# A change to a kernel

A Trainium2 kernel in raw Bass. Each change is traced through the code before it is run; then its result is given, and at the end why.

## The inputs

From the reference program:

~~~python
kernel_name = 'mk_gps_d1_gnn_r8_f2d083'
~~~

The reference program's inputs, by name, type and shape:

~~~text
x: float32 [6250, 256]
src: int32 [100000]
dst: int32 [100000]
edge_type_4: int32 [100000]
L0_gnn_edge_emb: float32 [4, 256]
L0_gnn_Wq: float32 [256, 256]
L0_gnn_bq: float32 [256]
L0_gnn_Wk: float32 [256, 256]
L0_gnn_bk: float32 [256]
L0_gnn_Wv: float32 [256, 256]
L0_gnn_bv: float32 [256]
L0_gnn_Ws: float32 [256, 256]
L0_gnn_bs: float32 [256]
L0_mix_w_qkv: float32 [256, 768]
L0_mix_b_qkv: float32 [768]
L0_mix_norm_g: float32 [256]
L0_mix_norm_b: float32 [256]
L0_mix_w_fc1: float32 [256, 768]
L0_mix_b_fc1: float32 [768]
L0_mix_w_fc2: float32 [768, 256]
L0_mix_b_fc2: float32 [256]
L0_ffn_Wr: float32 [256, 8]
L0_ffn_br: float32 [8]
L0_ffn_W1: float32 [8, 256, 256]
L0_ffn_b1: float32 [8, 256]
L0_ffn_g1: float32 [8, 256]
L0_ffn_be1: float32 [8, 256]
L0_ffn_m1: float32 [8, 256]
L0_ffn_v1: float32 [8, 256]
L0_ffn_W2: float32 [8, 256, 256]
L0_ffn_b2: float32 [8, 256]
L0_ffn_g2: float32 [8, 256]
L0_ffn_be2: float32 [8, 256]
L0_ffn_m2: float32 [8, 256]
L0_ffn_v2: float32 [8, 256]
L0_ffn_Wo: float32 [8, 256, 256]
L0_ffn_bo: float32 [8, 256]
~~~

## The kernel

This version passes the check below. Parts that the changes do not touch are left out, as marked.

~~~python
from contextlib import ExitStack
import concourse.bass as bass
from concourse import mybir
ALU = mybir.AluOpType
ACT = mybir.ActivationFunctionType
AX_X = mybir.AxisListType.X
F32 = mybir.dt.float32
BF16 = mybir.dt.bfloat16
I32 = mybir.dt.int32
U32 = mybir.dt.uint32
P = 128
BIG_NEG = -1.0e30
FAR = 1 << 20
def ds(start, size):
    return bass.ds(start, size)
def gps_layer_kernel(nc, x, src, dst, etype, edge_emb, Wq, bq, Wk, bk, Wv, bv, Ws, bs,
                     w_qkv, b_qkv, norm_g, norm_b, w_fc1, b_fc1, w_fc2, b_fc2,
                     Wr, br, W1, b1, g1, be1, m1, v1, W2, b2, g2, be2, m2, v2, Wo, bo, out):
    N, D = x.shape
    E = src.shape[0]
    NTYPE = edge_emb.shape[0]
    H, C = 4, 64
    NW = -(-N // P)
    TAIL = N - (NW - 1) * P
    ET = -(-E // P)
    G = 8
    NS = -(-(ET + NW) // G) * G
    NB = -(-NS // P)
    NSP = NB * P
    NGR = NS // G
    AC = D + H
# ... lines 32 to 40 left out
    TG = 4
    NG = (NW - 1) // TG
    NM = MH // P
# ... lines 44 to 49 stand in the diff
    def reuse(g, ring):
        return g + (1 + CREDIT - ring)
    srcS = nc.dram_tensor("edges_src", [(ET + 1) * P], I32, kind="Internal").ap()
# ... lines 53 to 57 left out
    relD = nc.dram_tensor("rel_rows", [NSP, P], BF16, kind="Internal").ap()
# ... lines 59 to 63 left out
    with ExitStack() as ctx:
        def sb(name, shape, dt):
            return ctx.enter_context(nc.sbuf_tensor(name, shape, dt))
        sems = {}
        def sem(name):
            if name not in sems:
                sems[name] = ctx.enter_context(nc.semaphore(name))
            return sems[name]
        nodes = sb("nodes", [P, NW * AC], F32)
        rows = sb("rows", [P, 16 * NSP + 8], F32)
        alpha = sb("alpha", [P, NSP * H], F32)
        srcC = sb("srcC", [P, NSP], U32)
        relC = sb("relC", [P, NSP], F32)
        relR = sb("relR", [P, NSP], F32)
        absR = sb("absR", [P, NSP], F32)
        work = sb("work", [P, 9280], F32)
        wrow = sb("wrow", [1, NSP], U32)
# ... lines 81 to 89 left out
        iota_f = sb("iota_f", [P, P], F32)
# ... lines 91 to 99 left out
        ps = ctx.enter_context(nc.psum_tensor("ps", [P, 8 * 512], F32))
        def bank(i, a=0, b=512):
            return ps[:, 512 * i + a:512 * i + b]
# ... lines 103 to 150 left out
        tcol_u = tiny[:, 48:56].bitcast(U32)
# ... lines 152 to 156 left out
        kS = [work[:, 2048 + 256 * k:2048 + 256 * (k + 1)] for k in range(2)]
        vsS = [work[:, 2560 + 512 * k:2560 + 512 * (k + 1)] for k in range(2)]
        mkv = [work[:, 3584 + 512 * k:3584 + 512 * (k + 1)] for k in range(2)]
# ... lines 160 to 172 stand in the diff
        bwR = rows[:, 2 * RW:3 * RW]
        penR = rows[:, 3 * RW:4 * RW]
# ... lines 175 to 180 stand in the diff
        def slot_n(i):
            return nodes[:, i * NSP:(i + 1) * NSP]
        def cut(t, at, n):
# ... lines 184 to 187 left out
        m_s = [cut(rows, W4 * (4 + b), W4) for b in range(2)]
        m_x1 = cut(rows, W4 * 6, W4)
# ... lines 190 to 229 left out
            def link(ins):
                state[0] += 1
                ins.then_inc(sem(name), 1)
                eng.wait_ge(sem(name), state[0])
# ... lines 234 to 236 left out
        def _(sp):
            sp.dma_start(o_this, dst[0:E - 1].rearrange("(a b) -> a b", b=OC)).then_inc(sem("order_in"), 16)
            sp.dma_start(o_next, dst[1:E].rearrange("(a b) -> a b", b=OC)).then_inc(sem("order_in"), 16)
            sp.dma_start(srcS[0:E].rearrange("(a b) -> a b", a=160), src.rearrange("(a b) -> a b", a=160)).then_inc(sem("edges"), 16)
            sp.dma_start(dstS[0:E].rearrange("(a b) -> a b", a=160), dst.rearrange("(a b) -> a b", a=160)).then_inc(sem("edges"), 16)
            sp.wait_ge(sem("pads_set"), 1)
            one = lambda t, a, b: t[a:b].rearrange("(a b) -> a b", a=1)
            sp.dma_start(one(srcS, E, (ET + 1) * P), iota8_i[0:1, 0:(ET + 1) * P - E]).then_inc(sem("edges"), 16)
            sp.dma_start(one(dstS, E, ET * P), iota8_i[0:1, 256:256 + ET * P - E]).then_inc(sem("edges"), 16)
            sp.dma_start(one(dstS, ET * P, (ET + 1) * P), iota8_i[0:1, 384:384 + P]).then_inc(sem("edges"), 16)
# ... lines 247 to 255 left out
            sp.dma_start(nodes[0:TAIL, (NW - 1) * D:NW * D], x[(NW - 1) * P:N, :]).then_inc(sem("x_in"), 16)
# ... lines 257 to 280 left out
            sp.dma_start(xnD.rearrange("(t p) d -> p t d", p=P), nodes[:, 0:NW * D].rearrange("p (t d) -> p t d", d=D)).then_inc(sem("xn_out"), 16)
            sp.wait_ge(sem("xn_out"), 16)
            sp.sem_inc(sem("xn_stored"), 1)
            sp.sem_inc(sem("stored"), CREDIT)
            def store(t, k):
                sp.wait_ge(sem("qk_sb"), done(t))
                sp.dma_start(kD[ds(t * P, P), :], kS[k]).then_inc(sem("proj_out"), 16)
                sp.wait_ge(sem("vs_sb"), done(t))
                sp.dma_start(vD[ds(t * P, P), :], vsS[k][:, 0:D]).then_inc(sem("proj_out"), 16)
                sp.dma_start(sD[ds(t * P, P), :], vsS[k][:, D:2 * D]).then_inc(sem("proj_out"), 16)
                sp.wait_ge(sem("proj_out"), t * 48 + 48)
                sp.sem_inc(sem("stored"), 1)
# ... lines 293 to 302 left out
            def rel_load(j, b):
                sp.wait_ge(sem("oh_made"), reuse(j, 2))
                sp.dma_start(relq[b], relD[ds(j * G, G), :].rearrange("(a g) e -> a (g e)", a=1).partition_broadcast(P)).then_inc(sem(f"relq_in{b}"), 16)
            def tiles(t, g, n):
                return t[ds(g * (TG * P), n * P), :].rearrange("(t p) d -> p t d", p=P)
            def mix_load(g, b, n):
                for t, o in ((xnD, m_xn[b]), (sD, m_s[b])):
# ... lines 310 to 313 left out
                    sp.dma_start(m_x[b][0:TAIL, 0:D], x[(NW - 1) * P:N, :]).then_inc(sem(f"mix_rows{b}"), 16)
            def mix_store(g, n):
                sp.wait_ge(sem("m_out"), done(g))
                sp.dma_start(tiles(resD, g, n), m_x1[:, 0:n * D].rearrange("p (t d) -> p t d", d=D)).then_inc(sem("res_out"), 16)
                sp.wait_ge(sem("res_out"), g * 16 + 16)
                sp.sem_inc(sem("res_stored"), 1)
            def pass1(g, b, n, nxt):
                for p in range(PIECES):
                    rel_load(g * PIECES + p, p % 2)
                    if p == 0 and nxt:
                        if nxt == 1:
                            sp.wait_ge(sem("m_x_zero"), 1)
                        sp.wait_ge(sem("m_out"), reuse(g + 1, 2))
                        mix_load(g + 1, 1 - b, nxt)
                mix_store(g, n)
            sp.sem_inc(sem("res_stored"), CREDIT)
            sp.wait_ge(sem("rel_out"), 16)
            sp.wait_ge(sem("att_used"), 1)
            mix_load(0, 0, TG)
            with sp.Fori(0, NG // 2 - 1) as it:
                for b in range(2):
                    pass1(it * 2 + b, b, TG, TG)
            pass1(NG - 2, 0, TG, TG)
            pass1(NG - 1, 1, TG, 1)
            pass1(NG, 0, 1, 0)
            sp.wait_ge(sem("ex_cols"), 1)
            for i, w in enumerate((W1, W2, Wo)):
                sp.dma_start(rows[:, NE * NF * D * i:NE * NF * D * (i + 1)].rearrange("p (e n) -> p e n", n=D), w.rearrange("e (k p) n -> p (e k) n", p=P)).then_inc(sem("exp_in"), 16)
            sp.dma_start(e_bo, bo).then_inc(sem("exp_in"), 16)
            sp.dma_start(e_wr, Wr.rearrange("(k p) n -> p k n", p=P)).then_inc(sem("exp_in"), 16)
            sp.dma_start(e_br, br.rearrange("(a n) -> a n", a=1).partition_broadcast(P)).then_inc(sem("exp_in"), 16)
# ... lines 345 to 349 left out
            def out_store(g, b, n):
# ... lines 351 to 353 left out
                else:
                    sp.dma_start(out[(NW - 1) * P:N, :], f_y[b][0:TAIL, 0:D]).then_inc(sem("out_sent"), 16)
# ... lines 356 to 362 stand in the diff
                if later:
                    sp.wait_ge(sem("y_init"), done(g))
                    res_load(g + 2, b, later)
                out_store(g, b, n)
            with sp.Fori(0, NG // 2 - 1) as it:
                for b in range(2):
                    experts(it * 2 + b, b, TG, TG)
            experts(NG - 2, 0, TG, 1)
            experts(NG - 1, 1, TG, 0)
            experts(NG, 0, 1, 0)
            sp.wait_ge(sem("out_sent"), 16 * (NG + 1))
        @block.gpsimd
        def _(pool):
            pool.iota(iota_s, pattern=[[1, NSP]], base=0, channel_multiplier=0, allow_small_or_imprecise_dtypes=True).then_inc(sem("iotas"), 1)
            pool.iota(iota_f[:, :], pattern=[[1, P]], base=0, channel_multiplier=0, allow_small_or_imprecise_dtypes=True).then_inc(sem("iotas"), 1)
            pool.iota(iota_p[:, :], pattern=[[0, 1]], base=0, channel_multiplier=1, allow_small_or_imprecise_dtypes=True).then_inc(sem("iotas"), 1)
            pool.iota(icol[:, 0:NB], pattern=[[P, NB]], base=0, channel_multiplier=1, allow_small_or_imprecise_dtypes=True).then_inc(sem("iotas"), 1)
            pool.memset(ident[:, :], 0.0).then_inc(sem("ident"), 1)
            pool.wait_ge(sem("ident"), 1)
            pool.affine_select(out=ident[:, :], in_=ident[:, :], compare_op=ALU.not_equal, fill=1.0,
                               base=0, pattern=[[-1, P]], channel_multiplier=1).then_inc(sem("ident"), 1)
            pool.memset(ones[:, :], 1.0).then_inc(sem("iotas"), 1)
            pool.wait_ge(sem("edges"), 80)
            pool.iota(iota8_i, pattern=[[1, NK], [0, G]], base=0, channel_multiplier=0).then_inc(sem("iotas"), 1)
# ... lines 387 to 391 left out
            def moved(ins):
# ... lines 393 to 395 left out
                pool.sem_inc(sem("sort_seen"), 1)
# ... lines 397 to 418 left out
            _, unsorted = nc.values_load_multi_w_load_instructions(o_flag, engines=(pool.engine,), min_val=0, max_val=1)
# ... lines 420 to 468 left out
            pool.sem_inc(sem("edges_sorted"), 1)
            pool.wait_ge(sem("steps"), 1)
            for b in range(NB):
                for t, o in ((srcS, sg_i), (dstS, dg_i)):
# ... lines 473 to 494 stand in the diff
            act.sem_inc(sem("a_in"), CREDIT)
            act.sem_inc(sem("r4T_sb"), CREDIT)
            act.sem_inc(sem("xT_sb"), CREDIT)
# ... lines 498 to 501 left out
            def front(t, k):
                act.wait_ge(sem("xT_ps"), reuse(t, 2))
                act.activation(xs[k], nodes[:, ds(t * D, D)], ACT.Copy)
                act.activation(r4s[k], r4[:, ds(t * NTYPE, NTYPE)], ACT.Copy).then_inc(sem("a_in"), 1)
                act.wait_ge(sem("r4T_ps"), done(t))
                act.activation(r4T[k], bank(k, 0, P)[0:NTYPE, :], ACT.Copy).then_inc(sem("r4T_sb"), 1)
                act.wait_ge(sem("xT_ps"), done(t))
                act.wait_ge(sem("gram_ps"), reuse(t, 2))
                act.activation(xT[k], bank(2 + k), ACT.Copy).then_inc(sem("xT_sb"), 1)
# ... lines 511 to 514 left out
            act.sem_inc(sem("m_T_sb"), CREDIT)
            act.sem_inc(sem("m_std"), CREDIT)
            act.sem_inc(sem("gelu"), CREDIT)
            act.wait_ge(sem("a_neg"), 1)
            for i in range(2):
                act.activation(a_sm[:, i * C:(i + 1) * C], a_sm[:, i * C:(i + 1) * C], ACT.Exp, bias=a_v[1][:, i:i + 1],
                               scale=1.0 / C ** 0.5, accum_out=a_v[2][:, i:i + 1]).then_inc(sem("a_exp"), 1)
            def mix(g, p, n):
                if p == 0:
                    act.wait_ge(sem("m_T_ps"), done(g))
                    for i in range(NF):
                        ins = act.activation(m_T[:, i * TG * P:i * TG * P + n * P], bank(4 + i, 0, n * P), ACT.Copy)
                    ins.then_inc(sem("m_T_sb"), 1)
                if p == 1:
                    act.wait_ge(sem("m_var"), done(g))
                    act.activation(m_rs[:, 0:n], m_rs[:, 0:n], ACT.Sqrt).then_inc(sem("m_std"), 1)
                if p in (4, 5):
                    for i in range(NM // 2):
                        m = NM // 2 * (p - 4) + i
                        act.wait_ge(sem("fc1_ps"), done(g * NM + m))
                        act.activation(m_gT[:, m * TG * P:m * TG * P + n * P], bank(4 + m % 2, 0, n * P), ACT.Gelu,
                                       bias=m_col[:, 2 * NF + m:2 * NF + m + 1]).then_inc(sem("gelu"), 1)
            def pass1(g, n):
                for p in range(PIECES):
                    mix(g, p, n)
            with act.Fori(0, NG // 2) as it:
                for b in range(2):
                    pass1(it * 2 + b, TG)
            pass1(NG, 1)
            act.wait_ge(sem("shifted"), 1)
# ... lines 545 to 556 stand in the diff
            for l in range(2):
                ins = act.activation(e_sc[l], e_sc[l], ACT.Sqrt)
            ins.then_inc(sem("e_std"), 1)
            def first_part(g, b, n, q):
# ... lines 561 to 571 left out
                if q == 5:
                    act.wait_ge(sem("f_wT_ps"), done(g))
                    act.activation(f_wT[:, 0:n * P], bank(6, 0, n * P)[0:NE, :], ACT.Copy).then_inc(sem("f_wT_sb"), 1)
            def layer(l, u, e, n):
                s_ps, s_sb, o = (("l1_ps", "h1_sb", f_h1), ("l2_ps", "h2_sb", f_h2))[l]
                for m in range(NF):
# ... lines 578 to 580 left out
                    if m == 0 and l == 1:
                        act.wait_ge(sem("l3_ps"), reuse(u, 2))
# ... lines 583 to 601 left out
        def _(pe):
            for s in ("r4T_ps", "es_ps", "xT_ps", "qk_ps", "vs_ps", "mkv_ps", "gram_ps", "hist_ps", "qg_ps", "agg_ps", "m_T_ps", "x1_ps", "m_hT_ps", "fc1_ps",
                      "fc2_ps", "f_T_ps", "lg_ps", "f_wT_ps", "bo_ps", "l1_ps", "l2_ps", "l3_ps"):
                pe.sem_inc(sem(s), CREDIT)
# ... lines 606 to 623 left out
            turn(relR, 0).then_inc(sem("rel_ps"), 1)
# ... lines 625 to 627 left out
            pe.matmul(bank(4, 0, NK), loh[0][:, 0:P], koh[0][:, 0:NK], start=False, stop=False, skip_group_check=True).then_inc(sem("hist_zero"), 1)
            with pe.Fori(0, HT // (2 * G)) as it:
                for b in range(2):
                    c = it * 2 + b
                    pe.wait_ge(sem("oneh"), done(c))
# ... lines 633 to 643 left out
            def front(t, k):
                pe.wait_ge(sem("a_in"), done(t))
                pe.wait_ge(sem("xp_made"), reuse(t, 2))
# ... lines 647 to 649 left out
                pe.wait_ge(sem("xp_made"), done(t))
                pe.wait_ge(sem("xT_sb"), reuse(t, 2))
# ... lines 652 to 654 left out
            def project(t, k, n):
                pe.wait_ge(sem("xT_sb"), done(t))
                for s_ps, s_sb, bk_, lhs, w in (("mkv_ps", "mkv_sb", 6, 0, w_mix[:, :, D:3 * D]),
                                                ("qk_ps", "qk_sb", 4, 2, w_gnn[:, :, 0:2 * D]),
                                                ("vs_ps", "vs_sb", 5, 2, w_gnn[:, :, 2 * D:4 * D])):
                    pe.wait_ge(sem(s_sb), reuse(t, 1))
# ... lines 661 to 663 left out
                pe.wait_ge(sem("mkv_sb"), done(t))
# ... lines 665 to 695 left out
            pe.wait_ge(sem("qk_sb"), done(NW - 1))
            pe.wait_ge(sem("vs_sb"), done(NW - 1))
            def mix(g, b, p, n):
                if p == 0:
                    pe.wait_ge(sem(f"mix_rows{b}"), (g - b) * 24 + 48)
                    pe.wait_ge(sem("gelu"), done(g * NM - 1))
                    for t in range(n):
                        for i in range(NF):
                            last = pe.transpose(bank(4 + i, t * P, (t + 1) * P), m_xn[b][:, t * D + i * P:t * D + (i + 1) * P], ident[:, :])
                    last.then_inc(sem("m_T_ps"), 1)
                if p == 1:
                    pe.wait_ge(sem("m_T_sb"), done(g))
                    pe.wait_ge(sem("m_out"), reuse(g, 1))
                    for t in range(n):
                        for i in range(NF):
                            last = pe.matmul(bank(6 + t // 2, t % 2 * D, (t % 2 + 1) * D), m_T[:, i * TG * P + t * P:i * TG * P + (t + 1) * P], w_qf[:, i, :], start=(i == 0), stop=(i == 1))
                    last.then_inc(sem("x1_ps"), 1)
                if p == 3:
                    pe.wait_ge(sem("m_z"), done(g))
                    for t in range(n):
                        for i in range(NF):
                            last = pe.transpose(bank(4 + i, t * P, (t + 1) * P), m_xn[b][:, t * D + i * P:t * D + (i + 1) * P], ident[:, :])
                    last.then_inc(sem("m_hT_ps"), 1)
                if p in (4, 5):
                    pe.wait_ge(sem("m_hT_sb"), done(g))
                    for k in range(NM // 2):
                        m = NM // 2 * (p - 4) + k
                        if m >= 2:
                            pe.wait_ge(sem("gelu"), done(g * NM + (m - 2)))
                        for i in range(NF):
                            last = pe.matmul(bank(4 + m % 2, 0, n * P), w_f1[:, i, m * P:(m + 1) * P], m_hT[:, i * TG * P:i * TG * P + n * P], start=(i == 0), stop=(i == 1))
                        last.then_inc(sem("fc1_ps"), 1)
                if p in (6, 7):
                    pe.wait_ge(sem("gelu"), done(g * NM + (NM - 1)))
                    last = None
                    for t in range(2 * (p - 6), min(n, 2 * (p - 6) + 2)):
                        for m in range(NM):
                            last = pe.matmul(bank(6 + t // 2, t % 2 * D, (t % 2 + 1) * D), m_gT[:, m * TG * P + t * P:m * TG * P + (t + 1) * P], w_f2[:, m, :], start=(m == 0), stop=(m == NM - 1))
                    if p == 7 and last is not None or n == 1 and p == 6:
                        last.then_inc(sem("fc2_ps"), 1)
            def edges(j, b):
                _, win = nc.values_load_multi_w_load_instructions(wrow[0:1, ds(j * G, G)], engines=(pe.engine,), min_val=0, max_val=NW - 1)
                pe.wait_ge(sem("oh_made"), done(j))
                for h in range(2):
                    pe.wait_ge(sem("prod_made"), reuse(j * 2 + h, 2))
                    for g in range(4):
                        s = 4 * h + g
                        last = pe.matmul(ps[:, 1024 * h + 256 * g:1024 * h + 256 * (g + 1)], oh[b][:, s * P:(s + 1) * P],
                                         nodes[:, ds(win[s] * D, D)], start=True, stop=True)
                    last.then_inc(sem("qg_ps"), 1)
# ... lines 746 to 757 stand in the diff
                for b in range(NB):
                    last = pe.transpose(ps[:, 1024 * h + b * P:1024 * h + (b + 1) * P], al[:, h, b * P:(b + 1) * P], ident[:, :])
                last.then_inc(sem("row_turn"), 1)
            pe.wait_ge(sem("ends_made"), 1)
            for i in range(4):
                for b in range(NB):
                    last = pe.transpose(ps[0:H, 1024 * i + b * P:1024 * i + (b + 1) * P], ends[i][:, b * H:(b + 1) * H], ident[:, :])
            last.then_inc(sem("ends_turn"), 1)
            pe.wait_ge(sem("carry_made"), 1)
            for i in range(2):
                for b in range(NB):
                    last = pe.transpose(bank(i, b * H, (b + 1) * H), carry[i][:, b * P:(b + 1) * P], ident[0:H, 0:H])
# ... lines 770 to 772 left out
            for h in range(H):
                for b in range(NB):
                    n = h * NB + b
# ... lines 776 to 790 stand in the diff
            last.then_inc(sem("par_turn"), 1)
            def first_part(g, b, n, q):
                if q == 2:
                    pe.wait_ge(sem("f_z_made"), done(g))
                    pe.wait_ge(sem("y_init"), reuse(g, 1))
# ... lines 796 to 815 left out
            def layer(l, u, e, b, n):
# ... lines 817 to 819 left out
                for m in range(NF):
                    pe.wait_ge(sem(s_sb), reuse(u * NF + m, 2))
# ... lines 822 to 824 left out
            def last_layer(u, e, n):
                pe.wait_ge(sem("h2_sb"), done(u * NF + (NF - 1)))
                pe.wait_ge(sem("y_made"), reuse(u, 1))
# ... lines 828 to 845 left out
            with pe.Fori(0, NG // 2 - 1) as it:
                for b in range(2):
                    experts(it * 2 + b, b, TG, TG)
            experts(NG - 2, 0, TG, TG)
            experts(NG - 1, 1, TG, 1)
# ... lines 851 to 857 stand in the diff
            def link(ins):
                link_n[0] += 1
                ins.then_inc(sem("link"), 1)
                dve.wait_ge(sem("link"), link_n[0])
# ... lines 862 to 864 left out
            dve.memset(nodes[:, (NW - 1) * D:NW * D], 0.0).then_inc(sem("x_pad_set"), 1)
# ... lines 866 to 870 left out
            dve.tensor_reduce(o_sum[0:OR, :], o_gt, AX_X, ALU.add).then_inc(sem("order_seen"), 1)
# ... lines 872 to 891 left out
            for h in range(2):
                dve.tensor_tensor(cmp[0:1, h * w2:(h + 1) * w2], iota_s[0:1, h * w2:(h + 1) * w2], bank(1 + h, 0, w2)[0:1, :], ALU.subtract).then_inc(sem("t_row"), 1)
            dve.wait_ge(sem("t_row"), 2)
            link(dve.tensor_scalar(wrow[:, :], cmp[0:1, :], float(NW - 1), None, ALU.min))
            dve.sem_inc(sem("tcol_sb"), 1)
# ... lines 897 to 901 left out
            dve.scalar_tensor_tensor(out=key_f, in0=key_f, scalar=float(NTYPE), in1=hy_i, op0=ALU.mult, op1=ALU.add).then_inc(sem("hist_rows"), 1)
# ... lines 903 to 911 left out
            dve.tensor_copy(keyC, ps[:, 6 * 512:6 * 512 + HT]).then_inc(sem("hist_cols"), 1)
# ... lines 913 to 915 left out
            dve.tensor_copy(srcC[:, :], ps[:, 1024:1024 + NSP]).then_inc(sem("srcC_made"), 1)
            dve.wait_ge(sem("srcC_made"), 1)
            dve.tensor_copy(relB, relR[:, :]).then_inc(sem("relB_made"), 1)
# ... lines 919 to 923 left out
            dve.sem_inc(sem("hist_z"), 1)
            dve.wait_ge(sem("hist_zero"), 1)
            with dve.Fori(0, HT // (2 * G)) as it:
                for b in range(2):
                    c = it * 2 + b
                    dve.wait_ge(sem("hist_ps"), reuse(c, 2))
# ... lines 930 to 932 left out
                    ins.then_inc(sem("oneh"), 1)
            dve.wait_ge(sem("x_in"), 80)
            with dve.Fori(0, NW) as t:
                dve.bn_stats(stats[:, ds(t * 6, 6)], nodes[:, ds(t * D, D)]).then_inc(sem("bn"), 1)
# ... lines 937 to 943 left out
            with dve.Fori(0, NW) as t:
                dve.tensor_scalar(nodes[:, ds(t * D, D)], nodes[:, ds(t * D, D)], mv[:, ds(t * 2, 1)], rstd[:, ds(t, 1)],
                                  ALU.subtract, ALU.mult).then_inc(sem("xn_made"), 1)
# ... lines 947 to 952 left out
            dve.tensor_tensor(r4v, r4v, count.unsqueeze(2).broadcast_to([P, NW, NTYPE]), ALU.mult).then_inc(sem("r4_made"), 1)
# ... lines 954 to 956 left out
            def front(t, k):
                dve.wait_ge(sem("es_ps"), done(t))
                dve.tensor_tensor(xp[k], bank(k, P, P + D), xs[k], ALU.add).then_inc(sem("xp_made"), 1)
            def evacuate(t, k):
                dve.wait_ge(sem("mkv_ps"), done(t))
                dve.wait_ge(sem("gram_ps"), reuse(t, 2))
                dve.tensor_tensor(mkv[k], bank(6), b_mix[:, D:3 * D], ALU.add).then_inc(sem("mkv_sb"), 1)
                dve.wait_ge(sem("qk_ps"), done(t))
                dve.tensor_tensor(nodes[:, ds(t * D, D)], bank(4, 0, D), b_gnn[:, 0:D], ALU.add)
                dve.wait_ge(sem("stored"), reuse(t, 2))
                dve.tensor_tensor(kS[k], bank(4, D, 2 * D), b_gnn[:, D:2 * D], ALU.add).then_inc(sem("qk_sb"), 1)
                dve.wait_ge(sem("vs_ps"), done(t))
                dve.tensor_tensor(vsS[k], bank(5), b_gnn[:, 2 * D:4 * D], ALU.add).then_inc(sem("vs_sb"), 1)
# ... lines 970 to 987 left out
            dve.tensor_scalar(a_v[1], a_v[0], -1.0 / C ** 0.5, None, ALU.mult).then_inc(sem("a_neg"), 1)
# ... lines 989 to 1006 left out
            dve.sem_inc(sem("att_used"), 1)
            def chained(name, base):
                state = [0]
                def add(ins):
                    state[0] += 1
                    ins.then_inc(sem(name), 1)
                    dve.wait_ge(sem(name), base + state[0])
                return add, state
            def halves(t, n):
                return [(t[:, c * 2 * D:min(n, 2 * c + 2) * D], c, (min(n, 2 * c + 2) - 2 * c) * D) for c in range(-(-n // 2))]
            def mix(g, b, p, n, go):
                three = lambda t: t[:, 0:n * D].rearrange("p (t d) -> p t d", d=D)
                brow = lambda a: b_mix[:, a * D:(a + 1) * D].unsqueeze(1).broadcast_to([P, n, D])
                if p == 1:
                    dve.wait_ge(sem("x1_ps"), done(g))
                    dve.wait_ge(sem("res_stored"), reuse(g, 1))
                    go(dve.tensor_tensor(m_x1[:, 0:n * D], ps[:, 6 * 512:6 * 512 + n * D], m_xn[b][:, 0:n * D], ALU.add))
                    go(dve.tensor_tensor(three(m_x1), three(m_x1), brow(0), ALU.add))
                    for t in range(n):
                        ins = dve.bn_stats(m_st[:, t * 6:(t + 1) * 6], m_x1[:, t * D:(t + 1) * D])
                    go(ins)
                    dve.memset(spare[:, 1:2], 0.0)
                    for t in range(n):
                        ins = dve.bn_aggr(m_mv[:, t * 2:(t + 1) * 2], m_st[:, t * 6:(t + 1) * 6])
                    go(ins)
                    dve.tensor_scalar(m_rs[:, 0:n], m_mv[:, 0:2 * n].rearrange("p (t c) -> p c t", c=2)[:, 1, :], EPS, None, ALU.add).then_inc(sem("m_var"), 1)
                if p == 2:
                    dve.wait_ge(sem("m_std"), done(g))
                    go(dve.reciprocal(m_rs[:, 0:n], m_rs[:, 0:n]))
                    for t in range(n):
                        ins = dve.tensor_scalar(m_xn[b][:, t * D:(t + 1) * D], m_x1[:, t * D:(t + 1) * D], m_mv[:, 2 * t:2 * t + 1], m_rs[:, t:t + 1], ALU.subtract, ALU.mult)
                    ins.then_inc(sem("m_z"), 1)
                    dve.wait_ge(sem(f"mix_rows{b}"), (g - b) * 24 + 48)
                    go(dve.tensor_tensor(m_s[b][:, 0:n * D], m_s[b][:, 0:n * D], m_x[b][:, 0:n * D], ALU.add))
                if p == 3:
                    dve.wait_ge(sem("m_hT_ps"), done(g))
                    for i in range(NF):
                        ins = dve.tensor_scalar(m_hT[:, i * TG * P:i * TG * P + n * P], bank(4 + i, 0, n * P), m_col[:, i:i + 1], m_col[:, NF + i:NF + i + 1], ALU.mult, ALU.add)
                    ins.then_inc(sem("m_hT_sb"), 1)
                if p == 4:
                    go(dve.tensor_tensor(m_s[b][:, 0:n * D], m_s[b][:, 0:n * D], m_x1[:, 0:n * D], ALU.add))
                if p == 5:
                    go(dve.tensor_tensor(three(m_s[b]), three(m_s[b]), brow(1), ALU.add))
# ... lines 1050 to 1076 stand in the diff
            pass1(NG - 2, 0, TG)
            dve.memset(m_x[0][:, 0:D], 0.0).then_inc(sem("m_x_zero"), 1)
            pass1(NG - 1, 1, TG)
            pass1(NG, 0, 1)
            dve.memset(alpha[:, NGR * G * H:NSP * H], 0.0).then_inc(sem("alpha_pad"), 1)
            dve.wait_ge(sem("res_out"), 16 * (NG + 1))
            link(dve.tensor_scalar(slot_n(10), relR[:, :], 0.0, None, ALU.is_lt))
            link(dve.scalar_tensor_tensor(out=slot_n(10), in0=relR[:, :], scalar=float(P - 1), in1=slot_n(10), op0=ALU.is_gt, op1=ALU.add))
            link(dve.tensor_scalar(slot_n(10), slot_n(10), BIG_NEG, None, ALU.mult))
            inv = slot_n(10)
            fresh = slot_n(11)
            ab = absR[:, :].rearrange("p (b e) -> p b e", b=NB)
# ... lines 1089 to 1091 left out
            link(dve.tensor_scalar(penR.rearrange("p (h x) -> p h x", h=H), fresh.unsqueeze(1).broadcast_to([P, H, NSP]), BIG_NEG, None, ALU.mult))
# ... lines 1093 to 1111 left out
            dve.tensor_copy(ev[3], ab[:, :, P - 1:P].broadcast_to([P, NB, H])).then_inc(sem("ends_made"), 1)
# ... lines 1113 to 1130 left out
            dve.tensor_tensor(carry[0][:, 1:NSP], fsc[:, 0:Z], cont[:, 1:NSP], ALU.add)
            dve.tensor_tensor(carry[1][:, 0:Z], bsc[:, 1:NSP], cont[:, 1:NSP], ALU.add).then_inc(sem("carry_made"), 1)
            dve.wait_ge(sem("carry_turn"), 1)
            for i, e in ((0, 0), (1, P - 1)):
                link(dve.tensor_tensor(av[:, :, :, e], sv[i], bank(i, 0, NB * H).rearrange("p (b h) -> p b h", b=NB), ALU.max))
            dve.sem_inc(sem("carry_in"), 1)
            scans()
            link(dve.tensor_tensor(fwR, fwR, bwR, ALU.max))
            for i, e in ((0, 0), (1, P - 1)):
# ... lines 1140 to 1172 stand in the diff
                ins = dve.tensor_scalar(e_sc[l], e_par[l][:, 64:80], 0.001, None, ALU.add)
            ins.then_inc(sem("e_var"), 1)
            dve.wait_ge(sem("e_std"), 1)
            for l in range(2):
                pg, pb, pbe, pm = [e_par[l][:, 16 * i:16 * (i + 1)] for i in range(4)]
                link(dve.reciprocal(e_sc[l], e_sc[l]))
                link(dve.tensor_tensor(e_sc[l], e_sc[l], pg, ALU.mult))
                link(dve.tensor_tensor(e_sh[l], pb, pm, ALU.subtract))
                link(dve.tensor_tensor(e_sh[l], e_sh[l], e_sc[l], ALU.mult))
                link(dve.tensor_tensor(e_sh[l], e_sh[l], pbe, ALU.add))
            dve.sem_inc(sem("e_ready"), 1)
            def first_part(g, b, m, n, q, go):
# ... lines 1185 to 1187 left out
                if q == 0:
                    go(dve.tensor_scalar(f_rc[:, 0:n * H].rearrange("p (t h) -> p t h", h=H), av[:, :, D:AC], 1e-16, None, ALU.add))
                    go(dve.reciprocal(f_rc[:, 0:n * H], f_rc[:, 0:n * H]))
                    dve.wait_ge(sem("y_stored"), reuse(g, 2))
# ... lines 1192 to 1209 left out
                if q == 3:
# ... lines 1211 to 1213 left out
                    dve.tensor_tensor(l3, l3, f_m[:, 0:n].unsqueeze(2).broadcast_to([P, n, NE]), ALU.subtract).then_inc(sem("f_sub"), 1)
                if q == 4:
# ... lines 1216 to 1218 left out
                    dve.tensor_tensor(f_w[b][:, 0:n * NE].rearrange("p (t e) -> p t e", e=NE), l3, f_m[:, 0:n].unsqueeze(2).broadcast_to([P, n, NE]), ALU.mult).then_inc(sem("f_w_made"), 1)
                if q == 6:
                    dve.wait_ge(sem("bo_ps"), done(g))
                    dve.tensor_tensor(y[:, 0:n * D], ps[:, 6 * 512:6 * 512 + n * D], y[:, 0:n * D], ALU.add).then_inc(sem("y_init"), 1)
            def experts(g, b, m, n, nxt):
                go, state = chained("fchain", (g + 1) * 11)
# ... lines 1225 to 1236 left out
            go, _ = chained("fchain", 0)
# ... lines 1238 to 1269 left out
~~~

## The check

Each version is built for the chip and then run in the instruction-level simulator with its race detector on. The run must end, and the outputs must be finite and agree with the reference within bounds. A version can fail by a data race, a semaphore race, a deadlock, NaN or inf, wrong values, a read of memory that it has not written, or a refusal by the build. The simulator fills memory that was never written with NaN and refuses most reads of bytes that still belong to an earlier tile. The race detector takes semaphore waits and drains, with what follows from them, as order. Queue order serves between TensorE's matmuls and transposes, except in the row-tile case below; on another engine it does not order a compute instruction's write after an earlier compute instruction's read, whatever the distance. It also counts as data races, when nothing orders them, two engines on one PSUM bank and 32-partition quadrant, reads included; two matmuls from different row tiles of one tiling mode into one bank and quadrant; and two Pool instructions in which different Q7 cores both read or both write the same 16 partitions, the cores being counted from each operand's start partition. A wait on an engine's compute instruction covers its earlier compute instructions. Most reads of SBUF or PSUM bytes last written under another tensor's name are refused, padding included.

## Change 1, to the kernel above

~~~diff
--- before.py
+++ after.py
@@ -44,6 +44,9 @@
     NF = D // P
     PIECES = NGR // (NG + 1)
     assert NW == NG * TG + 1 and NG % 2 == 0 and PIECES * (NG + 1) == NGR and PIECES == 8 and NE == 8
+    HG = G // 2
+    NHF = 2 * NGR
+    KV = 4
     CREDIT = 2
     def done(g):
         return g + (1 + CREDIT)
@@ -160,13 +163,12 @@
         r4s = [work[:, 4608 + 4 * k:4608 + 4 * (k + 1)] for k in range(2)]
         r4T = [work[0:NTYPE, 4616 + 128 * k:4616 + 128 * (k + 1)] for k in range(2)]
         gramS = work[:, 4900:4900 + 256]
-        kv = [work[:, G * AC * b:G * AC * (b + 1)] for b in range(2)]
+        kv = [work[:, HG * AC * b:HG * AC * (b + 1)].rearrange("p (g a) -> p g a", a=AC) for b in range(KV)]
         oh = [work[:, 2 * G * AC + G * P * b:2 * G * AC + G * P * (b + 1)] for b in range(2)]
-        prod = work[:, 2 * G * AC + 2 * G * P:2 * G * AC + 2 * G * P + G * D]
-        relq = [work[:, 2 * G * AC + 2 * G * P + G * D + G * P // 2 * b:
-                     2 * G * AC + 2 * G * P + G * D + G * P // 2 * (b + 1)].bitcast(BF16) for b in range(2)]
+        relq = [work[:, 2 * G * AC + 2 * G * P + G * P // 2 * b:2 * G * AC + 2 * G * P + G * P // 2 * (b + 1)].bitcast(BF16) for b in range(2)]
+        ohh = [work[:, 2 * G * AC + HG * P * b:2 * G * AC + HG * P * (b + 1)] for b in range(4)]
         idx = [tiny[:, 128 + G * b:128 + G * (b + 1)].bitcast(U32) for b in range(2)]
-        assert 2 * G * AC + 2 * G * P + G * D + G * P <= 9280
+        assert 2 * G * AC + 3 * G * P <= 9280
         RW = H * NSP
         atR = rows[:, 0:RW]
         fwR = rows[:, RW:2 * RW]
@@ -175,6 +177,11 @@
         penN = rows[:, 3 * RW + 1:4 * RW + 1]
         ends = [ends_all[:, i * NB * H:(i + 1) * NB * H] for i in range(4)]
         saved = [ends_all[:, (4 + i) * NB * H:(5 + i) * NB * H] for i in range(2)]
+        base_w = absR[0:1, 0:NSP // HG].bitcast(U32)
+        base_f = absR[0:1, NSP // 2:NSP // 2 + NSP // HG]
+        slot_w = relR[0:1, :].bitcast(U32)
+        zeros = absR[:, NSP - AC // 2:NSP].bitcast(BF16)
+        assert NSP // 2 + NSP // HG <= NSP - AC // 2
         def line(i):
             return nodes[0:H, i * NSP:(i + 1) * NSP]
         carry = [line(8), line(9)]
@@ -356,7 +363,7 @@
                 sp.wait_ge(sem("out_sent"), g * 16 + 16)
                 sp.sem_inc(sem("y_stored"), 1)
             sp.sem_inc(sem("y_stored"), CREDIT)
-            sp.wait_ge(sem("acc_made"), done(NGR * G - 1))
+            sp.wait_ge(sem("acc_made"), done(NHF - 1))
             res_load(0, 0, TG)
             res_load(1, 1, TG)
             def experts(g, b, n, later):
@@ -473,22 +480,26 @@
                     pool.indirect_dma_start(out=o[:, b * P:(b + 1) * P], out_offset=None, in_=t.rearrange("(t e) -> t e", e=P),
                                             in_offset=bass.IndirectOffsetOnAxis(ap=tcol_u[:, b:b + 1], axis=0)).then_inc(sem("rows_in"), 16)
             def gather(j, b, m, table):
+                pool.wait_ge(sem("kv_used"), j * 2 + 1)
                 pool.tensor_copy(idx[b], srcC[:, ds(m * G, G)]).then_inc(sem("idx_made"), 1)
                 pool.wait_ge(sem("idx_made"), j + 1)
                 pool.sem_inc(sem("gathers_begun"), 1)
-                for g in range(G):
-                    pool.indirect_dma_start(out=kv[b][:, g * AC:g * AC + D], out_offset=None, in_=table,
-                                            in_offset=bass.IndirectOffsetOnAxis(ap=idx[b][:, g:g + 1], axis=0)).then_inc(sem(f"kv_in{b}"), 16)
+                for h in range(2):
+                    if h:
+                        pool.wait_ge(sem("kv_used"), j * 2 + (h + 1))
+                        pool.sem_inc(sem("gathers_begun"), 1)
+                    for g in range(HG):
+                        pool.indirect_dma_start(out=kv[2 * b + h][:, g, 0:D], out_offset=None, in_=table,
+                                                in_offset=bass.IndirectOffsetOnAxis(ap=idx[b][:, HG * h + g:HG * h + g + 1], axis=0)).then_inc(sem(f"kv_in{2 * b + h}"), 16)
+            pool.sem_inc(sem("kv_used"), KV)
             pool.wait_ge(sem("proj_out"), NW * 48)
             pool.wait_ge(sem("srcC_made"), 1)
             pool.wait_ge(sem("att_used"), 1)
             with pool.Fori(0, NGR // 2) as it:
                 for b in range(2):
-                    pool.wait_ge(sem("kv_used"), reuse(it * 2 + b, 2))
                     gather(it * 2 + b, b, it * 2 + b, kD)
             with pool.Fori(0, NGR // 2) as it:
                 for b in range(2):
-                    pool.wait_ge(sem("kv_used"), reuse(it * 2 + (b + NGR), 2))
                     gather(it * 2 + (b + NGR), b, it * 2 + b, vD)
         @block.scalar
         def _(act):
@@ -545,12 +556,11 @@
             act.activation(atR, atR, ACT.Exp).then_inc(sem("ex_made"), 1)
             act.sem_inc(sem("ex_in"), CREDIT)
             act.wait_ge(sem("ex_cols"), 1)
-            with act.Fori(0, NGR // 2) as it:
-                for b in range(2):
-                    j = it * 2 + b
-                    act.wait_ge(sem("agg_used"), reuse(j, 2))
-                    act.activation(kv[b].rearrange("p (g a) -> p g a", g=G)[:, :, D:AC],
-                                   alpha[:, ds(j * (G * H), G * H)].rearrange("p (g h) -> p g h", g=G), ACT.Copy).then_inc(sem("ex_in"), 1)
+            with act.Fori(0, NHF // KV) as it:
+                for b in range(KV):
+                    i = it * KV + b
+                    act.wait_ge(sem("kv_used"), i + (NHF + 1))
+                    act.activation(kv[b][:, :, D:AC], alpha[:, ds(i * (HG * H), HG * H)].rearrange("p (g h) -> p g h", g=HG), ACT.Copy).then_inc(sem("ex_in"), 1)
             for q in ("f_std", "f_T_sb", "f_exp", "f_wT_sb", "h1_sb", "h2_sb"):
                 act.sem_inc(sem(q), CREDIT)
             act.wait_ge(sem("e_var"), 1)
@@ -746,12 +756,14 @@
             def pass1(g, b, n):
                 for p in range(PIECES):
                     mix(g, b, p, n)
-                    edges(g * PIECES + p, p % 2)
+                    if g is not NG or p < PIECES - 1:
+                        edges(g * PIECES + (p + 1), (p + 1) % 2)
+            edges(0, 0)
             with pe.Fori(0, NG // 2) as it:
                 for b in range(2):
                     pass1(it * 2 + b, b, TG)
             pass1(NG, 0, 1)
-            pe.wait_ge(sem("alpha_made"), done(2 * NGR - 1))
+            pe.wait_ge(sem("kv_used"), NHF + KV)
             pe.wait_ge(sem("alpha_pad"), 1)
             al = alpha[:, :].rearrange("p (s h) -> p h s", h=H)
             for h in range(H):
@@ -776,15 +788,20 @@
                     last = pe.transpose(ps[:, 1024 * h + b * P:1024 * h + (b + 1) * P], atR[:, n * P:(n + 1) * P], ident[:, :])
                 last.then_inc(sem("col_turn"), 1)
             pe.wait_ge(sem("ex_cols"), 1)
-            with pe.Fori(0, NGR // 2) as it:
-                for b in range(2):
-                    j = it * 2 + b
-                    pe.wait_ge(sem("oh2_made"), done(j))
-                    pe.wait_ge(sem("ex_in"), done(j))
-                    for g in range(G):
-                        pe.wait_ge(sem("acc_made"), reuse(j * G + g, 2))
-                        pe.matmul(bank(g % 2, 0, AC), oh[b][:, g * P:(g + 1) * P], kv[b][:, g * AC:(g + 1) * AC],
-                                  start=True, stop=True).then_inc(sem("agg_ps"), 1)
+            pe.wait_ge(sem("slots_made"), 1)
+            with pe.Fori(0, NHF // KV) as it:
+                for b in range(KV):
+                    i = it * KV + b
+                    _, place = nc.values_load_multi_w_load_instructions(slot_w[0:1, ds(i * HG, HG)], engines=(pe.engine,), min_val=0, max_val=HG - 1)
+                    pe.wait_ge(sem("acc_made"), reuse(i, 2))
+                    for g in range(HG):
+                        pe.matmul(bank(4 * (b % 2) + g, 0, AC), zeros[:, 0:P], zeros, start=True, stop=False, skip_group_check=True)
+                    pe.wait_ge(sem("oh2_made"), done(i))
+                    pe.wait_ge(sem("ex_in"), done(i))
+                    for g in range(HG):
+                        last = pe.matmul(ps[:, ds(place[g] * 512 + 2048 * (b % 2), AC)], ohh[b][:, g * P:(g + 1) * P], kv[b][:, g, :],
+                                         start=False, stop=False, skip_group_check=True)
+                    last.then_inc(sem("agg_ps"), 1)
             pe.wait_ge(sem("exp_in"), 256)
             for l in range(2):
                 last = pe.transpose(bank(2, l * 80, (l + 1) * 80), e_prow[l][0:80, :], ident[0:80, 0:80])
@@ -851,7 +868,7 @@
             experts(NG, 0, 1, 0)
         @block.vector
         def _(dve):
-            for s in ("oneh", "xp_made", "mkv_sb", "qk_sb", "vs_sb", "oh_made", "prod_made", "alpha_made", "kv_used", "oh2_made", "agg_used", "acc_made",
+            for s in ("oneh", "xp_made", "mkv_sb", "qk_sb", "vs_sb", "oh_made", "prod_made", "oh2_made", "acc_made",
                       "m_var", "m_z", "m_hT_sb", "m_out", "f_var", "f_z_made", "f_sub", "f_w_made", "y_init", "y_made"):
                 dve.sem_inc(sem(s), CREDIT)
             link_n = [0]
@@ -1050,27 +1067,28 @@
                 if p == 7:
                     dve.wait_ge(sem("fc2_ps"), done(g))
                     dve.tensor_tensor(m_x1[:, 0:n * D], ps[:, 6 * 512:6 * 512 + n * D], m_s[b][:, 0:n * D], ALU.add).then_inc(sem("m_out"), 1)
-            def scores(j, b, m):
+            def one_hots(j, b, m):
                 dve.wait_ge(sem(f"relq_in{b}"), m * 16 + 16)
                 dve.tensor_scalar(oh[b], relq[b], iota_p[:, 0:1], None, ALU.is_equal).then_inc(sem("oh_made"), 1)
-                dve.wait_ge(sem(f"kv_in{b}"), m * (16 * G) + 16 * G)
+            def scores(j, b, m):
                 for h in range(2):
+                    dve.wait_ge(sem(f"kv_in{2 * b + h}"), m * (16 * HG) + 16 * HG)
                     dve.wait_ge(sem("qg_ps"), done(j * 2 + h))
-                    dve.wait_ge(sem("alpha_made"), reuse(j * 2 + h, 2))
-                    dve.tensor_tensor(prod[:, 1024 * h:1024 * (h + 1)].rearrange("p (g d) -> p g d", g=4),
-                                      kv[b][:, 4 * h * AC:4 * (h + 1) * AC].rearrange("p (g a) -> p g a", g=4)[:, :, 0:D],
+                    dve.tensor_tensor(kv[2 * b + h][:, :, 0:D], kv[2 * b + h][:, :, 0:D],
                                       ps[:, 1024 * h:1024 * (h + 1)].rearrange("p (g d) -> p g d", g=4), ALU.mult).then_inc(sem("prod_made"), 1)
                 for h in range(2):
                     dve.wait_ge(sem("prod_made"), done(j * 2 + h))
-                    dve.tensor_reduce(alpha[:, ds((j * 2 + h) * (4 * H), 4 * H)], prod[:, 1024 * h:1024 * (h + 1)].rearrange("p (s c) -> p s c", c=C),
-                                      AX_X, ALU.add).then_inc(sem("alpha_made"), 1)
-                dve.sem_inc(sem("kv_used"), 1)
+                    dve.tensor_reduce(alpha[:, ds((j * 2 + h) * (4 * H), 4 * H)].rearrange("p (g h) -> p g h", g=HG),
+                                      kv[2 * b + h][:, :, 0:D].rearrange("p g (h c) -> p g h c", c=C), AX_X, ALU.add).then_inc(sem("kv_used"), 1)
             def pass1(g, b, n):
                 go, state = chained("mchain", g * 8)
                 for p in range(PIECES):
+                    if g is not NG or p < PIECES - 1:
+                        one_hots(g * PIECES + (p + 1), (p + 1) % 2, g * (PIECES // 2) + (p + 1) // 2)
                     scores(g * PIECES + p, p % 2, g * (PIECES // 2) + p // 2)
                     mix(g, b, p, n, go)
                 assert state[0] == 8
+            one_hots(0, 0, 0)
             with dve.Fori(0, NG // 2 - 1) as it:
                 for b in range(2):
                     pass1(it * 2 + b, b, TG)
@@ -1140,33 +1158,44 @@
                 link(dve.tensor_copy(av[:, :, :, e], sv[i]))
             dve.tensor_tensor(atR, atR, fwR, ALU.subtract).then_inc(sem("shifted"), 1)
             dve.memset(nodes[:, :], 0.0).then_inc(sem("acc_zero"), 1)
+            dve.memset(zeros, 0.0)
+            link(dve.tensor_copy(base_f, wrow[0:1, :].rearrange("p (i g) -> p i g", g=HG)[:, :, 0]))
+            link(dve.tensor_scalar(base_f, base_f, float(NW - HG), None, ALU.min))
+            link(dve.tensor_copy(base_w, base_f))
+            dve.tensor_tensor(slot_w.rearrange("p (i g) -> p i g", g=HG), wrow[0:1, :].rearrange("p (i g) -> p i g", g=HG),
+                              base_f.unsqueeze(2).broadcast_to([1, NSP // HG, HG]), ALU.subtract).then_inc(sem("slots_made"), 1)
+            dve.wait_ge(sem("slots_made"), 1)
             for h in range(H):
                 dve.wait_ge(sem("col_turn"), h + 1)
                 ins = dve.tensor_copy(alpha[:, :].rearrange("p (s h) -> p h s", h=H)[:, h, :], ps[:, 1024 * h:1024 * h + NSP])
             ins.then_inc(sem("ex_cols"), 1)
             dve.wait_ge(sem("ex_cols"), 1)
             dve.wait_ge(sem("acc_zero"), 1)
-            with dve.Fori(0, NGR // 2) as it:
-                for b in range(2):
-                    j = it * 2 + b
-                    _, win = nc.values_load_multi_w_load_instructions(wrow[0:1, ds(j * G, G)], engines=(dve.engine,), min_val=0, max_val=NW - 1)
-                    dve.tensor_tensor(oh[b].rearrange("p (g n) -> p g n", g=G), relC[:, ds(j * G, G)].unsqueeze(2).broadcast_to([P, G, P]),
-                                      iota_f[:, :].unsqueeze(1).broadcast_to([P, G, P]), ALU.is_equal)
-                    dve.wait_ge(sem(f"kv_in{b}"), it * (16 * G) + (NGR // 2 * 16 * G + 16 * G))
-                    v4 = kv[b].rearrange("p (g a) -> p g a", g=G)[:, :, 0:D]
-                    for g in range(G):
-                        vg = kv[b][:, g * AC:g * AC + D].rearrange("p (h c) -> p h c", h=H)
-                        ins = dve.tensor_tensor(vg, vg, alpha[:, ds((j * G + g) * H, H)].unsqueeze(2).broadcast_to([P, H, C]), ALU.mult)
-                    ins.then_inc(sem("oh2_made"), 1)
-                    for g in range(G):
-                        i = j * G + g
-                        dve.wait_ge(sem("agg_ps"), done(i))
-                        dve.wait_ge(sem("acc_made"), done(i - 1))
-                        acc = nodes[:, ds(win[g] * AC, AC)]
-                        dve.tensor_tensor(acc, acc, bank(g % 2, 0, AC), ALU.add).then_inc(sem("acc_made"), 1)
-                    dve.sem_inc(sem("agg_used"), 1)
-                    dve.sem_inc(sem("kv_used"), 1)
-            dve.wait_ge(sem("acc_made"), done(NGR * G - 1))
+            def weigh(i, b, m):
+                dve.tensor_tensor(ohh[b].rearrange("p (g n) -> p g n", g=HG), relC[:, ds(i * HG, HG)].unsqueeze(2).broadcast_to([P, HG, P]),
+                                  iota_f[:, :].unsqueeze(1).broadcast_to([P, HG, P]), ALU.is_equal)
+                dve.wait_ge(sem(f"kv_in{b}"), m * (16 * HG) + (NHF // KV * 16 * HG + 16 * HG))
+                v4 = kv[b][:, :, 0:D].rearrange("p g (h c) -> p g h c", h=H)
+                dve.tensor_tensor(v4, v4, alpha[:, ds(i * (HG * H), HG * H)].rearrange("p (g h) -> p g h", g=HG).unsqueeze(3).broadcast_to([P, HG, H, C]),
+                                  ALU.mult).then_inc(sem("oh2_made"), 1)
+            def add_up(i, b):
+                _, base = nc.values_load_multi_w_load_instructions(base_w[0:1, ds(i, 1)], engines=(dve.engine,), min_val=0, max_val=NW - HG)
+                dve.wait_ge(sem("agg_ps"), done(i))
+                dve.sem_inc(sem("kv_used"), 1)
+                dve.wait_ge(sem("acc_made"), done(i - 1))
+                acc = nodes[:, ds(base[0] * AC, HG * AC)].rearrange("p (s a) -> p s a", s=HG)
+                dve.tensor_tensor(acc, acc, ps[:, 2048 * (b % 2):2048 * (b % 2 + 1)].rearrange("p (s a) -> p s a", s=HG)[:, :, 0:AC], ALU.add).then_inc(sem("acc_made"), 1)
+            weigh(0, 0, 0)
+            with dve.Fori(0, NHF // KV - 1) as it:
+                for b in range(KV):
+                    weigh(it * KV + (b + 1), (b + 1) % KV, it + (b + 1) // KV)
+                    add_up(it * KV + b, b)
+            for b in range(KV):
+                i = NHF - KV + b
+                if b < KV - 1:
+                    weigh(i + 1, b + 1, NHF // KV - 1)
+                add_up(i, b)
+            dve.wait_ge(sem("acc_made"), done(NHF - 1))
             dve.wait_ge(sem("par_turn"), 1)
             for l in range(2):
                 link(dve.tensor_copy(e_par[l], bank(2, l * 80, (l + 1) * 80)))
~~~

### Trace

1. The diff, hunk by hunk.
 - Constants HG=4, NHF=2*NGR, KV=4.
 - `work`: four half-size `kv` buffers, `prod` removed, `relq` moved, new `ohh`.
 - New views `base_w`, `base_f`, `zeros` on absR and `slot_w` on relR.
 - SP waits on `acc_made` of NHF-1.
 - Pool gathers by halves, with `kv_used` counted per half and `kv_in0..3`.
 - ACT copies alpha into the tail columns of `kv` per half.
 - PE issues `edges` one piece ahead and waits on `kv_used` in place of `alpha_made`.
 - PE aggregation moves to banks 0-3 and 4-7, with zeroing matmuls and register-held places.
 - DVE loses some credits; `one_hots` is split from `scores` and issued one piece ahead.
 - DVE builds base and slot tables, then runs `weigh` and `add_up` per half.

2. Space in `work`. AC = 256+4 = 260. Four `kv` halves of 1040 words fill 0..4160, the old extent. `oh` keeps 4160..6208. `relq` takes 6208..7232, inside the old `prod`. `ohh` lies over `oh`, which phase 2 no longer needs. Nothing grows, so the layout closes.

3. Credits on `kv_used`. Pool adds 4; DVE adds one per half from the reduction in `scores`. After half i the value is i+5. `gather(j)` waits 2j+1 for half 2j, which means half 2j-4 was consumed: the previous user of that buffer. For j=0 and 1 the waits are 1, 2, 3, 4, met by the credits. For j=2 the wait is 5, half 0 reduced. At j=NGR it is NHF+1, half NHF-4 reduced. DVE's increments follow a `kv_in` wait, hence Pool's credit, so the increments are ordered.

4. Could the new `idx[b]` copy overwrite indices still being read by the second half's gathers? For j=2 the wait of 5 needs half 0's reduction. `scores(0)` waits on `kv_in0` and `kv_in1` in its first loop, before any reduction. Both halves of the gather have landed. In phase 2, `weigh(i+1)` waits on the next half before `add_up(i)` raises `kv_used`. Closed.

5. `scores` in place. The multiply writes the same `kv` access pattern that it reads, with one PSUM input, and the reduction waits `prod_made`. PE's `edges(j+1)` waits `prod_made` of reuse((j+1)*2+h, 2), the read of the same PSUM half in piece j. `one_hots(j+1)` overwrites the `oh` of piece j-1, and `scores(j-1)` had waited on `qg_ps` for both halves of that piece. Closed.

6. The one-ahead order against its feeder. DVE `pass1` now runs, per p: `one_hots(g*8 + p+1, (p+1)%2, g*4 + (p+1)//2)`, `scores(g*8+p)`, `mix(g,b,p)`. `one_hots` opens with `dve.wait_ge(sem(f"relq_in{b}"), m * 16 + 16)`. The increments come from SP's `rel_load(j, b)`, whose loop the diff does not touch.
 - First trip: `one_hots(0,0,0)` waits `relq_in0` ≥ 16, given by rel_load(0).
 - g=0, p=0: `one_hots(1,1,0)` waits `relq_in1` ≥ 16. rel_load(1) waits `oh_made` of reuse(1,2)=2, the credit. Fine.
 - g=0, p=1: `one_hots(2,0,1)` waits 32. rel_load(2) waits `oh_made` ≥ 3, given by one_hots(0). Fine.
 - g=0, p=6: `one_hots(7,1,3)` waits `relq_in1` ≥ 64, the fourth odd load, rel_load(7). That load waits `oh_made` ≥ 8, given by one_hots(5). Fine.
 - g=0, p=7: the guard `g is not NG or p < PIECES - 1` holds, so `one_hots(8, 0, 4)` is issued before `scores(7)` and `mix(0,0,7)`. It waits `relq_in0` ≥ 80, the fifth even load: pieces 0, 2, 4, 6, 8. So rel_load(8) is needed.

7. When does SP issue rel_load(8)? SP's `pass1(0,...)` loads pieces 0..7, then calls `mix_store(g, n)`, which begins `sp.wait_ge(sem("m_out"), done(g))`. For g=0 that is `m_out` ≥ 3. rel_load(8) belongs to SP's next `pass1`, after that wait.

8. Who raises `m_out` to 3? The credit is 2, from DVE's list. The only other printed increment is DVE's `mix` at `p == 7`: `dve.tensor_tensor(m_x1..., ALU.add).then_inc(sem("m_out"), 1)`. That stands after `one_hots(8,0,4)` in DVE's stream, and DVE is blocked there at `relq_in0` = 64. Each engine has its own instruction stream, as the Trainium skill's architecture page says, so a blocked wait stops all later DVE instructions.

9. Does anything break the cycle? Another load of `relq_in0` would do, but the printed `rel_load` has one call site, the loop in `pass1`; the omitted lines 293-302 stand before its definition. In the old order `scores(7)` and `mix(0,0,7)` came first and needed only rel_load(7), so `m_out` reached 3 and SP went on. The cycle is SP waiting for DVE's piece 7 mix, DVE waiting for SP's piece 8 load. It occurs on every schedule, at the end of group 0.

10. Remaining places. `zeros` (memset, bf16 view), `base_w` and `slot_w` are written before `slots_made`, on which PE waits. Consecutive windows step by at most one if the table is the merge its clamp suggests, so place stays in 0..3; the omitted lines decide. Each zeroing matmul sets the bits of its columns, so the later start=False matmuls add, as the PSUM page of the Trainium skill describes.

11. End of aggregation. After half NHF-1, PE waits only `exp_in` and transposes into bank 2. Its last `acc_made` wait, reuse(NHF-1,2), covers `add_up(NHF-3)`. `add_up(NHF-2)` reads banks 0-3, bank 2 included, and nothing printed orders it before that transpose. `oh2_made` of NHF-1 comes from `weigh(NHF-1)`, issued before that add. This is a second fault, a bank 2 race, in a later phase.

12. Ranking. The bank 2 race lies beyond group 0 and is never reached, since DVE and SP stop in group 0. Nothing before that point was found unordered. The forecast is a hang: SP in `mix_store(0)`, DVE in `one_hots(8, 0, 4)`.

Verdict before the run: it deadlocks (chance of passing: 3 in 100).

### Result

The version deadlocked.

~~~text
DeadlockException: Deadlock detected!
simulate(): machine quiescent with 10 timeline(s) still parked — deadlock:
  Core 0: DVE waits for SP, SP waits for DVE.
  The program has branches, so an instruction said to be still to come may never run.
  Core 0: DVE is stuck at I-8271 (TensorScalarPtr, kernel.py:1072): relq_in0 (Sem129) is 64 and must be >= 80. SP I-191 (DMACopy, kernel.py:312) adds 16 on each pass of its loop, and SP is stuck in that loop at I-10067; 19 more instructions would add to it.
  Core 0: SP is stuck at I-10067 (FusedRegOps, just before kernel.py:324): m_out (Sem130) is 2 and must be >= 3. DVE I-8303 (TensorTensor, kernel.py:1069) would add 1, but comes 9 instructions after I-8271, where DVE is stuck; 4 more instructions would add to it.
  Core 0: PE is stuck at I-10297 (FusedRegOps, just before kernel.py:753): oh_made (Sem128) is 10 and must be >= 11. DVE I-7946 (TensorScalarPtr, kernel.py:1072) adds 1 on each pass of its loop, and DVE is stuck in that loop at I-8271; 38 more instructions would add to it.
  Core 0: ACT is stuck at I-1292 (Activation, kernel.py:537): m_T_ps (Sem177
~~~

## Trying a fix

Steps 6 to 9 found this fault. DVE is parked at `relq_in0` 64 of 80, the wait of `one_hots(8, 0, 4)`, and SP at `m_out` 2 of 3, in `mix_store(0)`. The repair tried here issues piece 8's load before that store. The unordered bank 2 read of step 11 is mended too.

~~~diff
--- before.py
+++ after.py
@@ -327,5 +327,6 @@
             def pass1(g, b, n, nxt):
                 for p in range(PIECES):
-                    rel_load(g * PIECES + p, p % 2)
+                    if g is not NG or p < PIECES - 1:
+                        rel_load(g * PIECES + (p + 1), (p + 1) % 2)
                     if p == 0 and nxt:
                         if nxt == 1:
@@ -338,4 +339,5 @@
             sp.wait_ge(sem("att_used"), 1)
             mix_load(0, 0, TG)
+            rel_load(0, 0)
             with sp.Fori(0, NG // 2 - 1) as it:
                 for b in range(2):
@@ -803,4 +805,5 @@
                                          start=False, stop=False, skip_group_check=True)
                     last.then_inc(sem("agg_ps"), 1)
+            pe.wait_ge(sem("acc_made"), done(NHF - 1))
             pe.wait_ge(sem("exp_in"), 256)
             for l in range(2):
~~~

SP now issues `rel_load` one piece ahead, as DVE consumes it. Load 8 waits `oh_made` of piece 6, which DVE raises at p = 5, so `mix_store(0)` follows it safely. The guard keeps the total at NGR loads. The added `acc_made` wait needs only matmuls that PE has already issued, so it closes no cycle. The remaining risk is the aggregation phase, which has not yet run, and its window places, which rest on left-out lines. Chance of passing: 83 in 100.

The patched version passed the check.

The run confirms the one-ahead `rel_load` order; it was not on a chip. The patch cures the deadlock and keeps the change. The `acc_made` hunk was not tested alone: bank 2 needs only `done(NHF - 2)`, so the wait gives up overlap with the last add. The forecast's "needs only matmuls that PE has already issued" holds: `add_up(NHF - 1)` also stands behind `weigh(NHF - 1)`, which waits on `kv_in3`, but PE had already waited on the `oh2_made` of `weigh(NHF - 1)` before its last aggregation matmuls. No wait there needs the transposes, so no cycle closes.

## Why change 1 failed

A load that an engine waits for must not stand, in its feeder's stream, behind a wait for a signal that the engine raises only after its own wait. Inside a group SP's old order still met this; at the group boundary `mix_store` stood in between. Before the change, DVE's `mix` at `p == 7` stood before the next group's first use of `relq`, which protected these lines.

A chip would hang too: the engines run separate instruction streams joined only by semaphores, as the Trainium skill's architecture page states, and these two waits are in the code. Not run on a chip.

The trace in hindsight. The forecast of a hang was right, and steps 6 to 8 decided it. Step 9 rested partly on left-out lines for other call sites of `rel_load`. The message names one DMACopy and says that 19 more instructions would add, 20 in all. That is the four even pieces of each of the five times SP's `pass1` is built (two in the loop, three after it), so it fits. Step 10's place range rested on left-out lines; the patched version ran through the aggregation and passed, which supports it for the inputs of the check. Step 11's second fault was never seen in a run: the failing version stopped before it, and the patched version already has the wait. It rests on the printed code alone; left-out lines raise part of `exp_in`.

To carry over. When one engine's step is moved earlier in its stream, check whether the load it waits for is issued by its feeder only after a signal that the same engine now raises later in its own stream.
